# A change to a kernel

A Trainium2 kernel in raw Bass. Each change is traced through the code before it is run; then its result is given, and at the end why.

## The inputs

From the reference program:

~~~python
kernel_name = 'mk_adaln_d2_jaxref_r8_0a7223'
~~~

The reference program's inputs, by name, type and shape:

~~~text
L0_attn_x: float32 [4, 512, 256]
L0_attn_Wq: float32 [256, 256]
L0_attn_Wkv: float32 [32, 256]
L0_attn_Wo: float32 [256, 256]
L0_ffn_router_weight: float32 [64, 256]
L0_ffn_router_bias: float32 [64]
L0_ffn_expert_bias: float32 [64, 256]
L0_c: float32 [4, 256]
L0_wmod: float32 [256, 1536]
L1_attn_Wq: float32 [2048, 256]
L1_attn_Wk: float32 [2048, 256]
L1_attn_Wv: float32 [2048, 256]
L1_attn_Wo: float32 [256, 2048]
L1_attn_gq: float32 [128]
L1_attn_gk: float32 [128]
L1_ffn_lut: float32 [16]
L1_ffn_gate_idx: int32 [688, 256]
L1_ffn_up_idx: int32 [688, 256]
L1_ffn_down_idx: int32 [256, 688]
L1_c: float32 [4, 256]
L1_wmod: float32 [256, 1536]
~~~

## The kernel

This version passes the check below. Parts that the changes do not touch are left out, as marked.

~~~python
from contextlib import ExitStack
import concourse.bass as bass
from concourse import mybir
F32 = mybir.dt.float32
F32R = mybir.dt.float32r
BF16 = mybir.dt.bfloat16
I32 = mybir.dt.int32
ALU = mybir.AluOpType
ACT = mybir.ActivationFunctionType
AX = mybir.AxisListType
P = 128
NB = 4
SEQ = 512
QT = SEQ // P
D = 256
KT = D // P
# ... lines 17 to 19 left out
HG = 4
NG = NH // HG
ITEMS = HG * QT
ITEMS0 = NH * QT
NE = 64
TOPK = 8
INTER = 688
MT = -(-INTER // P)
LAST = INTER - (MT - 1) * P
LUT = 16
PIECE = INTER // 2
NMOD = 6
SA, CA, GA, SB, CB, GB = range(NMOD)
NEWTON = 3
NORM_PARTS = 5 + NEWTON
# ... lines 35 to 41 left out
SHIFT = SLOTS * HD0
UNITS = tuple((j, h, n) for j, n in enumerate((1, 1, 2, 4)) for h in range(0, HG, n))
GU = len(UNITS)
SLOTS0 = NG * GU
# ... lines 46 to 48 left out
ROWS0 = SHIFT + NMP
TURN = 16
# ... lines 51 to 58 stand in the diff
PT_TILES = PT_STEP * (QT - 1) + QT
SCORE_BANKS = (3, 4, 2)
class Chain:
    def __init__(self, eng, sem):
        self.eng, self.sem, self.base, self.n = eng, sem, 0, 0
    def begin(self, base):
        self.base, self.n = base, 0
    def mark(self, ins):
        self.n += 1
        ins.then_inc(self.sem, 1)
    def wait(self):
        self.eng.wait_ge(self.sem, self.base + self.n)
    def step(self, ins):
        self.mark(ins)
        self.wait()
# ... lines 74 to 79 left out
    ch.step(dve.scalar_tensor_tensor(out=t, in0=t, scalar=-0.5, in1=v, op0=ALU.mult, op1=ALU.mult))
    ch.mark(dve.scalar_tensor_tensor(out=y, in0=t, scalar=1.5, in1=y, op0=ALU.add, op1=ALU.mult))
def at(s, lag, length):
    return [(s - lag - b * SLOTS0, b) for b in range(NB) if 0 <= s - lag - b * SLOTS0 < length]
def f32(ap):
    return ap.bitcast(F32)
def build(nc, a, out):
# ... lines 87 to 91 left out
    wffn_saved = nc.dram_tensor("wffn_saved", (P, 2 * KT * INTER + MT * D), F32).ap()
    with ExitStack() as top:
# ... lines 94 to 98 left out
        def sb(stack, name, shape, dt=F32):
            return stack.enter_context(nc.sbuf_tensor(name, shape, dt))
        bank = [top.enter_context(nc.psum_tensor(f"bank{i}", [P, 512], F32)) for i in range(8)]
# ... lines 102 to 109 left out
        hN = sb(top, "hN", [P, QT, D])
        hH = sb(top, "hH", [P, KT, SEQ], F32R)
        hL = sb(top, "hL", [P, KT, SEQ], F32R)
# ... lines 113 to 121 left out
        ytmp = sb(top, "ytmp", [P, 2, D])
        lut1 = sb(top, "lut1", [P, LUT])
        s0 = ExitStack()
        wmod = sb(s0, "wmod", [P, 2, KT, NMOD * D])
        qhi = sb(s0, "qhi", [P, 2, SEQ], BF16)
        qmi = sb(s0, "qmi", [P, 2, SEQ], BF16)
        qlo = sb(s0, "qlo", [P, 2, SEQ], BF16)
        khi = sb(s0, "khi", [P, SEQ], BF16)
        kmi = sb(s0, "kmi", [P, SEQ], BF16)
        qst = sb(s0, "qst", [P, NH * SEQ], BF16)
        gate0 = sb(s0, "gate0", [P, 2, NB, D])
        gsign = sb(s0, "gsign", [P, D])
        gmag = sb(s0, "gmag", [P, D])
        grows = sb(s0, "grows", [P, D])
        gffn = sb(s0, "gffn", [2 * VW, 2 * D])
        gb64 = sb(s0, "gb64", [NE, NB, D])
# ... lines 138 to 143 stand in the diff
        hFA = sb(s0, "hFA", [P, KT, SEQ])
        W0N = D + P + HD0 + D + NE
# ... lines 146 to 152 left out
        kmask = sb(s0, "kmask", [P, 4])
        nmp = sb(s0, "nmp", [P, NMP, ITEMS], BF16)
        nmt = sb(s0, "nmt", [P, NMP * ITEMS], BF16)
        q32 = sb(s0, "q32", [P, KT, SEQ])
        klo = sb(s0, "klo", [P, SEQ])
        kst = sb(s0, "kst", [P, NB * SEQ], BF16)
# ... lines 159 to 162 left out
        oH0 = sb(s0, "oH0", [P, KT, SEQ], F32R)
        oL0 = sb(s0, "oL0", [P, KT, SEQ], F32R)
        lg = sb(s0, "lg", [P, QT, NE])
        ex = sb(s0, "ex", [P, QT, NE + 1])
        rest = sb(s0, "rest", [P, QT, NE])
        top8 = sb(s0, "top8", [P, QT, TOPK])
        rsm = sb(s0, "rsm", [P, 4, QT])
        wT = sb(s0, "wT", [NE + 1, SEQ])
# ... lines 171 to 176 stand in the diff
        wgH = sb(s1, "wgH", [P, 3 * KT, HG * HD1], F32R)
        wgL = sb(s1, "wgL", [P, 3 * KT, HG * HD1], F32R)
# ... lines 179 to 192 left out
        gacc = sb(sg1, "gacc", [P, PIECE])
# ... lines 194 to 198 left out
        wraw = sb(s1, "wraw", [P, max(INTER, MT * D // 2)])
# ... lines 200 to 208 left out
        def xb(b, t, n=1):
            return x[:, bass.ds(b * QT + t, n), :]
        cols = bank[4][:, 0:2 * 4 * KT * NB].rearrange("p (c i k b) -> p c i k b", c=2, i=4, k=KT)
        def gate(tile, kind, b):
            return tile[:, kind, bass.ds(b, 1), :]
        def mm3(pe, o, wH, wL, mH, mL, start, stop):
            pe.matmul(o, wL, mH, start=start, stop=False)
            pe.matmul(o, wH, mL, start=False, stop=False)
            return pe.matmul(o, wH, mH, start=False, stop=stop)
        class Norm:
# ... lines 219 to 222 left out
            def dve_part(self, part, dve, ch, b, tiles=QT, at=0, carry=False):
                v, t, y, nb = (self.small[:, i, at:at + tiles] for i in range(4))
                half = lambda i: slice(i * tiles // 2, (i + 1) * tiles // 2)
                if part < 2:
                    if carry:
                        vector_carrier(dve)
                    for i in range(tiles)[half(part)]:
                        last = dve.bn_stats(stats[:, i, :], xb(b, i))
                    ch.mark(last)
                elif part == 2:
                    ch.wait()
                    if carry:
                        vector_carrier(dve)
                    for i in range(tiles):
                        last = dve.bn_aggr(mv[:, i, :], stats[:, i, :])
                    ch.step(last)
                    ch.mark(dve.tensor_scalar(v, mv[:, 0:tiles, 1], EPS, None, ALU.add))
                elif part == 3:
                    ch.wait()
                    rsqrt_seed(dve, ch, y, t, v)
                elif part < 4 + NEWTON:
                    rsqrt_newton(dve, ch, y, t, v)
                else:
                    ch.wait()
                    dve.scalar_tensor_tensor(out=nb, in0=mv[:, 0:tiles, 0], scalar=-1.0, in1=y, op0=ALU.mult,
                                             op1=ALU.mult).then_inc(self.st, 1)
# ... lines 249 to 258 left out
            def pe(self, pe, b, first=6):
                pe.wait_ge(self.h, b + 1)
                for k in range(KT):
                    for t in range(QT):
                        last = pe.transpose(bank[first + k][:, t * P:(t + 1) * P], self.xn[:, t, k * P:(k + 1) * P],
                                            identf[:, :])
                    last.then_inc(self.tp, 1)
# ... lines 266 to 271 left out
            def act_high(self, act, b, high):
                for k in range(KT):
                    act.wait_ge(self.hm, b * KT + k + 1)
                    act.activation(high[:, k, :], self.hf[:, k, :], ACT.Copy).then_inc(self.hi, 1)
            def dve_low(self, dve, b, high, low):
                for k in range(KT):
                    dve.wait_ge(self.hi, b * KT + k + 1)
                    dve.tensor_tensor(low[:, k, :], self.hf[:, k, :], f32(high[:, k, :]), ALU.subtract).then_inc(self.lo, 1)
            def wait_turned(self, eng, b):
                eng.wait_ge(self.tp, (b + 1) * KT)
            def wait_read(self, eng, b):
# ... lines 283 to 288 stand in the diff
        norm_f1 = Norm("norm_f1", 3, hN, hF, sm)
        loaded_c, loaded_w0, loaded_x, loaded_idx, loaded_misc = map(
            sem, ("loaded_c", "loaded_w0", "loaded_x", "loaded_idx", "loaded_misc"))
        loaded_m0, loaded_m, loaded_x0, consts, q_hi, k_hi = map(
            sem, ("loaded_m0", "loaded_m", "loaded_x0", "consts", "q_hi", "k_hi"))
# ... lines 294 to 299 stand in the diff
        q_loaded = [sem(f"q_loaded{g}") for g in range(NG)]
        s0_pe, max0, nm_turned, nm_ready, st_pe, exp0, pv0, o_copied, o_turned, oev0 = map(
            sem, ("scores0", "max0", "negmax_turned", "negmax_ready", "scoresT0", "exp0",
                  "pv0", "o_copied", "o_turned", "o0_ready"))
        ot_pe, ot_hi, ot_lo, y0_pe = map(sem, ("oT_pe", "oT_hi", "oT_lo", "y0_pe"))
        r_pe, r_nmax, r_exp, r_w, r_tp, r_wT, r_y, r_read = map(
            sem, ("route_pe", "route_max", "route_exp", "route_w", "route_tp", "route_wT", "route_y", "route_read"))
        h1_stored = sem("h1_stored")
        gat, gat_dma = sem("gathered"), sem("gathered_dma")
# ... lines 309 to 318 left out
        f_loaded, f_zero, f_hi, f_lo = map(sem, ("f_loaded", "f_zero", "f_hi", "f_lo"))
        gu_pe, f_silu, f_h, f_hhi, f_hlo, y2_pe, x2_add, stored = map(
            sem, ("gateup_pe", "silu", "f_h", "f_h_hi", "f_h_lo", "y2_pe", "x2_added", "stored"))
        carriers = [0]
        def vector_carrier(dve):
            dve.memset(pad[:, carriers[0]:carriers[0] + 1], 0.0)
# ... lines 325 to 330 stand in the diff
            sp.dma_start(cT[:, :, :, :], a["cT"]).then_inc(loaded_c, 16)
            wm = [a[f"wmod{l}"].rearrange("(k p) n -> p k n", p=P) for l in range(2)]
            sp.dma_start(x[:, 0:QT, :], x_v[:, 0:QT, :]).then_inc(loaded_x0, 16)
            sp.dma_start(wmod[:, 0, :, 0:2 * D], wm[0][:, :, 0:2 * D]).then_inc(loaded_m0, 16)
            for name, cols in (("wq0", WQ), ("wk0", WK), ("wv0", WV), ("wo0", WO), ("wr", WR)):
                sp.dma_start(w0[:, :, cols], a[name].rearrange("(k p) n -> p k n", p=P)).then_inc(loaded_w0, 16)
            sp.dma_start(kmask[:, :], a["kmask"]).then_inc(loaded_misc, 16)
            sp.dma_start(wmod[:, 0, :, 2 * D:], wm[0][:, :, 2 * D:]).then_inc(loaded_m, 16)
            sp.dma_start(wmod[:, 1, :, :], wm[1]).then_inc(loaded_m, 16)
            sp.dma_start(x[:, QT:, :], x_v[:, QT:, :]).then_inc(loaded_x, 16)
            sp.dma_start(gqk[:, 0:2], a["gqk"]).then_inc(gqk_ready, 16)
# ... lines 342 to 349 stand in the diff
            def load_q(b, g):
                sp.wait_ge(q_stored, (b + 1) * KT * 3 * 16)
                if b:
                    sp.wait_ge(st_pe, (b - 1) * SLOTS0 + (g + 1) * GU)
                for s, part in enumerate(Q_SLOT):
                    sp.dma_start(qst[s * HD0:(s + 1) * HD0, g * HG * SEQ:(g + 1) * HG * SEQ].rearrange("d (h t) -> d h t", h=HG),
                                 q_parts[part].rearrange("(h d) t -> d h t", d=HD0)[:, g * HG:(g + 1) * HG, b * SEQ:(b + 1) * SEQ]
                                 ).then_inc(q_loaded[g], 16)
            def load_negmax(b, g):
                sp.wait_ge(nm_turned, b * NG + g + 1)
                rows = qst[SHIFT:ROWS0, g * HG * SEQ:(g + 1) * HG * SEQ].rearrange("p (i j q) -> p i j q", j=QT, q=VW)
# ... lines 361 to 410 left out
        def _(pool):
# ... lines 412 to 432 left out
            pool.dma_start(gb64[:, :, :].rearrange("p b d -> p (b d)"),
                           gates[GB0].to_broadcast([NE, NB * D])).then_inc(gates_loaded, 16)
            pool.dma_start(ebg[NE:NE + 1, :, :].rearrange("p b d -> p (b d)"), gates[GS0]).then_inc(gates_loaded, 16)
            for tile, i, kind in ((gate0, 0, GA0), (gate0, 1, GC0), (gate1, 0, GA1), (gate1, 1, GB1)):
                pool.dma_start(tile[:, i, :, :].rearrange("p b d -> p (b d)"),
                               gates[kind].to_broadcast([P, NB * D])).then_inc(gates_loaded, 16)
            pool.wait_ge(gates_loaded, 6 * 16)
# ... lines 440 to 445 stand in the diff
                ins.then_inc(gat, 1)
                pool.wait_ge(gat, n[0])
            pool.dma_start(lut1[:, :], a["lut"].to_broadcast([P, LUT])).then_inc(loaded_idx, 16)
            jobs = [(a[f"idx_{w}"][k * P:(k + 1) * P, o:o + PIECE], P, PIECE, n * KT * INTER + k * INTER + o)
                    for n, w in enumerate(("gate", "up")) for k in range(KT) for o in range(0, INTER, PIECE)]
            jobs += [(a["idx_down"][m * P:min((m + 1) * P, INTER), :], min(P, INTER - m * P), D, 2 * KT * INTER + m * D)
# ... lines 452 to 458 stand in the diff
                if i:
                    pool.wait_ge(gat_dma, i * 16)
                if rows < P:
                    link(pool.memset(gacc[:, 0:cols], 0.0))
                for j in range(LUT):
                    link(pool.tensor_scalar(tmp if j else acc, part, float(j), lut1[0:rows, j:j + 1],
# ... lines 465 to 471 stand in the diff
            pool.wait_ge(w1_lo, NG * (3 * KT + HG))
            pool.memset(f32(wguL[:, :, :, INTER:]), 0.0).then_inc(f_zero, 1)
            strips = [((w * KT + k) * INTER, wguH[:, w, k, 0:INTER], wguL[:, w, k, 0:INTER])
# ... lines 475 to 488 stand in the diff
                pool.tensor_tensor(lo, raw, f32(hi), ALU.subtract).then_inc(f_lo, 1)
        @block.scalar
        def _(act):
# ... lines 492 to 494 left out
            def copy_cols(first, last):
                for kind in range(2):
# ... lines 497 to 527 stand in the diff
            act.activation(w0H[:, :, :], w0[:, :, :], ACT.Copy).then_inc(w0_hi, 1)
            norm_a0.act_scale(act, 0, 1)
            act.wait_ge(cols_pe, 1)
            copy_cols(0, 1)
            for n in range(PRE):
                pre0(n, 0)
            norm_a0.wait_turned(act, 0)
            norm_a0.act_scale(act, 1, 2, QT)
            act.wait_ge(cols_pe, 2)
            copy_cols(1, 4)
# ... lines 538 to 581 stand in the diff
                    act.dma_start(h1_saved[b, :, KT * SEQ:], f32(low[:, :, :]).rearrange("p k t -> p (k t)")).then_inc(h1_stored, 16)
            def split_w1(g, first=0, last=3 * KT + HG):
# ... lines 584 to 587 left out
                    act.activation(wgH[:, c, :], wg[:, c, :], ACT.Copy).then_inc(w1_hi, 1)
                if last > 3 * KT:
# ... lines 590 to 596 stand in the diff
                    act.wait_ge(st_pe, b * SLOTS0 + i + 1)
                    if h == 0 and b * NG + g > 0:
# ... lines 599 to 602 left out
                for i, b in at(s, VALUE + 1, SLOTS0):
                    if i % GU == GU - 1:
                        g = i // GU
# ... lines 606 to 612 stand in the diff
                    after0(n, b)
# ... lines 614 to 686 left out
        def _(dve):
            chains = [Chain(dve, s) for s in dchain]
# ... lines 689 to 691 left out
            norm_a0.dve(dve, ch, 0)
            dve.wait_ge(w0_hi, 1)
# ... lines 694 to 726 stand in the diff
            norm_a0.dve(dve, ch, 1, (NB - 1) * QT, QT)
            dve.wait_ge(rows_pe, 2)
            raw = bank[5][:, 0:D]
            ch.step(dve.tensor_scalar(gsign[:, :], raw, 0.0, 2.0, ALU.is_ge, ALU.mult))
            ch.step(dve.tensor_scalar(gsign[:, :], gsign[:, :], -1.0, None, ALU.add))
            ch.step(dve.tensor_tensor(gmag[:, :], raw, gsign[:, :], ALU.mult))
            dve.scalar_tensor_tensor(out=grows[:, :], in0=gmag[:, :], scalar=0.25, in1=gsign[:, :], op0=ALU.max,
                                     op1=ALU.mult).then_inc(rows_ready, 1)
            dve.wait_ge(rows_ready, 1)
            gb = grows[VW:2 * VW, :]
            dve.scalar_tensor_tensor(out=gffn[VW:2 * VW, 0:D], in0=bank[3][VW:2 * VW, D:2 * D], scalar=1.0, in1=gb,
                                     op0=ALU.add, op1=ALU.mult).then_inc(rows_ready, 1)
            dve.tensor_tensor(gffn[VW:2 * VW, D:2 * D], bank[3][VW:2 * VW, 0:D], gb, ALU.mult).then_inc(rows_ready, 1)
# ... lines 740 to 807 stand in the diff
                    dve.wait_ge(w1_hi, g * (3 * KT + HG) + c + 1)
# ... lines 809 to 815 stand in the diff
                    w = (t + 1) * P
                    to = g * ITEMS + h * QT + t
                    dve.wait_ge(s0_pe, b * SLOTS0 + i + 1)
                    dve.tensor_reduce(negmax[:, to:to + (heads - 1) * QT + 1:QT],
                                      bank[S_BANKS[(b * SLOTS0 + i) % 3]][:, 0:heads * w].rearrange("p (h k) -> p h k", h=heads),
# ... lines 821 to 831 left out
                for i, b in at(s, VALUE + 2, SLOTS0):
                    if i % GU == GU - 1:
# ... lines 834 to 840 left out
                        dve.tensor_tensor(
# ... lines 842 to 848 stand in the diff
                    after0(n, b)
            ch = chains[3]
            def add_y1(it, b):
                for t2 in range(2):
                    dve.wait_ge(y1_pe, it * 2 + t2 + 1)
                    dve.tensor_tensor(ytmp[:, :, :], bank[5 + t2][:, :].rearrange("p (t d) -> p t d", d=D),
# ... lines 855 to 858 left out
            def round1(it, before, norm=False):
# ... lines 860 to 879 left out
                for u in range(2 * QT):
                    rows = qk[:, u // 2, u % 2, :].rearrange("p (h d) -> p h d", d=HD1)
# ... lines 882 to 947 left out
        def _(pe):
            def columns(first, last):
                for kind in range(2):
                    for i in range(first, last):
                        l, *cs = NORM_MODS[i]
                        c = cs[kind]
                        for m in range(KT):
                            for k in range(KT):
                                mm = pe.matmul(cols[:, kind, i, m, :], wmod[:, l, k, c * D + m * P:c * D + (m + 1) * P],
# ... lines 957 to 959 left out
            pe.wait_ge(silu_c, 1)
# ... lines 961 to 978 stand in the diff
                    for k in range(KT):
# ... lines 980 to 986 stand in the diff
                                   k == 0, k == KT - 1)
                    last.then_inc(qkv_pe, 1)
                    for t in range(QT):
                        rows = slice(t * P, (t + 1) * P)
                        for k in range(KT):
                            last = mm3(pe, bank[7][:, t * HD0:(t + 1) * HD0], hH2[:, k, rows], hL2[:, k, rows],
                                       w0H[:, k, WV], w0L[:, k, WV], k == 0, k == KT - 1)
                    last.then_inc(qkv_pe, 1)
# ... lines 995 to 998 left out
            for j, (l, c) in enumerate(((0, GA), (0, GB), (1, GA), (1, GB))):
                for k in range(KT):
                    last = pe.matmul(bank[5][j * VW:(j + 1) * VW, 0:D], sc[:, l, k, :], wmod[:, l, k, c * D:(c + 1) * D],
                                     start=(k == 0), stop=(k == KT - 1))
            last.then_inc(rows_pe, 1)
            for k in range(KT):
                last = pe.matmul(bank[3][VW:2 * VW, :], sc[:, 0, k, :], wmod[:, 0, k, SB * D:(CB + 1) * D],
# ... lines 1006 to 1050 stand in the diff
                    for t in range(QT):
# ... lines 1052 to 1063 stand in the diff
                    if i % GU == 0:
                        pe.wait_ge(nm_ready, (b * NG + g + 1) * QT * 16)
                    if b == i == 0:
                        pe.wait_ge(rows_ready, 3)
                    pe.wait_ge(exp0, max(b * SLOTS0 + i - 1, 0))
                    to = bank[2 + i % 2][:, 0:heads * w].rearrange("p (h q) -> p h q", h=heads)
# ... lines 1070 to 1073 left out
                for i, b in at(s, 0, SLOTS0):
# ... lines 1075 to 1084 left out
                    to = bank[S_BANKS[(b * SLOTS0 + i) % 3]][:, 0:heads * w].rearrange("p (h k) -> p h k", h=heads)
# ... lines 1086 to 1103 left out
                for i, b in at(s, VALUE + 2, SLOTS0):
                    if i % GU == GU - 1:
                        pe.wait_ge(o_copied, b * NG + i // GU + 1)
# ... lines 1107 to 1113 stand in the diff
                    after0(n, b)
            def out_proj1(it):
                for t in range(QT):
                    rows = slice(t * P, (t + 1) * P)
# ... lines 1118 to 1124 left out
            def round1(g, it, first):
# ... lines 1126 to 1128 left out
                for u in range(3 * QT):
# ... lines 1130 to 1134 left out
                    rows = slice(t * P, (t + 1) * P)
# ... lines 1136 to 1225 left out
    kmask = np.zeros((P, 4), np.float32)
    kmask[SHIFT:, 3] = 1
    for s, part in enumerate(K_SLOT):
# ... lines 1229 to 1260 left out
~~~

## The check

Each version is built for the chip and then run in the instruction-level simulator with its race detector on. The run must end, and the outputs must be finite and agree with the reference within bounds. A version can fail by a data race, a semaphore race, a deadlock, NaN or inf, wrong values, a read of memory that it has not written, or a refusal by the build. The simulator fills memory that was never written with NaN and refuses most reads of bytes that still belong to an earlier tile. The race detector takes semaphore waits and drains, with what follows from them, as order. Queue order serves between TensorE's matmuls and transposes, except in the row-tile case below; on another engine it does not order a compute instruction's write after an earlier compute instruction's read, whatever the distance. It also counts as data races, when nothing orders them, two engines on one PSUM bank and 32-partition quadrant, reads included; two matmuls from different row tiles of one tiling mode into one bank and quadrant; and two Pool instructions in which different Q7 cores both read or both write the same 16 partitions, the cores being counted from each operand's start partition. A wait on an engine's compute instruction covers its earlier compute instructions. Most reads of SBUF or PSUM bytes last written under another tensor's name are refused, padding included.

## Change 1, to the kernel above

~~~diff
--- before.py
+++ after.py
@@ -51,8 +51,10 @@
 S_BANKS = (0, 1, 4)
 VALUE = TURN + 2
 PRE = SLOTS0
+PRE_LAG = -PRE - 1
 AFTER = SLOTS0 + VALUE + 1
-CHAIN = 49
+CHAIN = 63
+Q_ORDER = (1, 0)
 VW = 32
 LAG1 = 3
 PT_STEP = QT - 1
@@ -138,6 +140,7 @@
         ebg = sb(s0, "ebg", [NE + 1, NB, D])
         cT = sb(s0, "cT", [P, 2, KT, NB])
         sc = sb(s0, "sc", [P, 2, KT, VW])
+        yg0 = sb(s0, "yg0", [P, 2, 2, D])
         ones = sb(s0, "ones", [P, P])
         smA = sb(s0, "smA", [P, 4, NB * QT])
         hA = sb(s0, "hA", [P, QT, D])
@@ -171,6 +174,7 @@
         pT0 = [probs] + [sb(s0, f"pT0_{j}", [P, HG, SEQ - j * P]) for j in range(1, QT)]
         wf = sb(s0, "wf", [P, KT * SEQ])
         wft = sb(s0, "wft", [P, KT * SEQ])
+        fH, fL = (wmod[:, 0, k, 0:KT * SEQ].bitcast(F32R).rearrange("p (k t) -> p k t", k=KT) for k in range(KT))
         hH2, hL2 = (w[:, 0:KT * SEQ].bitcast(F32R).rearrange("p (k t) -> p k t", k=KT) for w in (wf, wft))
         s0.close()
         s1 = ExitStack()
@@ -283,6 +287,8 @@
                 eng.wait_ge(self.hm, (b + 1) * KT)
             def wait_ready(self, eng, b):
                 eng.wait_ge(self.lo, (b + 1) * KT)
+        def f0_high_low(b):
+            return (fH, fL) if b + 1 < NB else (hH, hL)
         norm_a0 = Norm("norm_a0", 0, hA, hFA, smA)
         norm_f0 = Norm("norm_f0", 1, hN, hF, sm)
         norm_a1 = Norm("norm_a1", 2, hN, hF, sm)
@@ -294,6 +300,8 @@
         silu_c, cols_pe, cols_ready, rows_pe, rows_ready, gates_saved, gates_loaded, ebg_ready = map(
             sem, ("silu_c", "cols_pe", "cols_ready", "rows_pe", "rows_ready", "gates_saved", "gates_loaded", "ebg_ready"))
         w0_hi, w0_lo = sem("w0_hi"), sem("w0_lo")
+        y0_gated, x0_add, hn_gated, x0b_add, pool_chain = map(
+            sem, ("y0_gated", "x0_added", "hn_gated", "x0b_added", "pool_chain"))
         qkv_pe, q_scaled, q_split, q_stored, k_low, k_read, v_read = map(
             sem, ("qkv_pe", "q_scaled", "q_split", "q_stored", "k_low", "k_read", "v_read"))
         dchain = [sem(f"dve_chain{i}") for i in range(6)]
@@ -325,6 +333,26 @@
             carriers[0] += 1
         def tensor_carrier(pe, o):
             pe.matmul(o, identb[:, :], identb[:, :], start=True, stop=True)
+        def split_q(eng, ch, b, j):
+            m = Q_ORDER[j]
+            eng.wait_ge(q_hi, b * KT + j + 1)
+            ch.step(eng.tensor_tensor(q32[:, m, :], q32[:, m, :], qhi[:, m, :], ALU.subtract))
+            eng.wait_ge(q_stored, b * KT * 3 * 16)
+            eng.tensor_copy(qmi[:, m, :], q32[:, m, :]).then_inc(q_split, 1)
+            eng.wait_ge(q_split, (b * KT + j) * 2 + 1)
+            eng.tensor_tensor(qlo[:, m, :], q32[:, m, :], qmi[:, m, :], ALU.subtract).then_inc(q_split, 1)
+        def select_k(eng, ch, b):
+            eng.wait_ge(k_low, b + 1)
+            if b == 0:
+                eng.wait_ge(loaded_misc, 48)
+            ch.step(eng.tensor_copy(kmi[:, :], klo[:, :]))
+            ch.step(eng.tensor_tensor(klo[:, :], klo[:, :], kmi[:, :], ALU.subtract))
+        def place_k(eng, ch, b):
+            ch.step(eng.tensor_scalar(klo[:, :], klo[:, :], kmask[:, 2:3], kmask[:, 3:4], ALU.mult, ALU.add))
+            ch.step(eng.scalar_tensor_tensor(out=klo[:, :], in0=kmi[:, :], scalar=kmask[:, 1:2], in1=klo[:, :],
+                                             op0=ALU.mult, op1=ALU.add))
+            eng.scalar_tensor_tensor(out=kst[:, b * SEQ:(b + 1) * SEQ], in0=khi[:, :], scalar=kmask[:, 0:1],
+                                     in1=klo[:, :], op0=ALU.mult, op1=ALU.add).then_inc(k_read, 1)
         block = top.enter_context(nc.Block())
         @block.sync
         def _(sp):
@@ -342,8 +370,8 @@
             sp.dma_start(ebias[:, :], a["ebias"]).then_inc(loaded_misc, 16)
             sp.dma_start(rbias[:, :], a["rbias"].to_broadcast([P, NE])).then_inc(loaded_misc, 16)
             def store_q(b):
-                for m in range(KT):
-                    sp.wait_ge(q_split, (b * KT + m + 1) * 2)
+                for j, m in enumerate(Q_ORDER):
+                    sp.wait_ge(q_split, (b * KT + j + 1) * 2)
                     for i, part in enumerate((qhi, qmi, qlo)):
                         sp.dma_start(q_parts[i, m * P:(m + 1) * P, b * SEQ:(b + 1) * SEQ],
                                      part[:, m, :]).then_inc(q_stored, 16)
@@ -440,6 +468,34 @@
             pool.wait_ge(loaded_misc, 48)
             pool.tensor_tensor(ebg[0:NE, :, :], ebias[:, :].rearrange("p (one d) -> p one d", one=1).to_broadcast([NE, NB, D]),
                                gb64[:, :, :], ALU.mult).then_inc(ebg_ready, 1)
+            ch_pool = Chain(pool, pool_chain)
+            def pre0(n, b):
+                if n in (9, 10):
+                    split_q(pool, ch_pool, b, n - 9)
+                elif n == 13:
+                    select_k(pool, ch_pool, b)
+                    place_k(pool, ch_pool, b)
+            def after0(n, b):
+                if n == 12:
+                    for t2 in range(2):
+                        pool.wait_ge(y0_gated, b * 2 + t2 + 1)
+                        pool.tensor_tensor(xb(b, 2 * t2, 2), xb(b, 2 * t2, 2), yg0[:, t2, :, :], ALU.add).then_inc(x0_add, 1)
+                elif n == 25:
+                    norm_f0.wait_turned(pool, b)
+                    for t2 in range(2):
+                        rows = hN[:, 2 * t2:2 * t2 + 2, :]
+                        pool.tensor_tensor(rows, rows, gate(gate0, 1, b).to_broadcast([P, 2, D]), ALU.mult).then_inc(hn_gated, 1)
+                elif n == 43:
+                    for t2 in range(2):
+                        pool.wait_ge(r_read, b * 2 + t2 + 1)
+                        x2 = xb(b, 2 * t2, 2)
+                        pool.tensor_tensor(x2, x2, hN[:, 2 * t2:2 * t2 + 2, :], ALU.add).then_inc(x0b_add, 1)
+            for s in range(-1, (NB - 1) * SLOTS0 + AFTER + CHAIN):
+                for n, b in at(s, PRE_LAG, PRE):
+                    if b:
+                        pre0(n, b)
+                for n, b in at(s, AFTER, CHAIN):
+                    after0(n, b)
             n = [0]
             def link(ins):
                 n[0] += 1
@@ -452,7 +508,7 @@
                      for m in range(MT)]
             pool.wait_ge(norm_a1.lo, NB * KT)
             pool.wait_ge(h1_stored, NB * 32)
-            for i, (src, rows, cols, at) in enumerate(jobs):
+            for i, (src, rows, cols, to) in enumerate(jobs):
                 part, acc, tmp = gidx[0:rows, 0:cols], gacc[0:rows, 0:cols], gtmp[0:rows, 0:cols]
                 pool.dma_start(part, src).then_inc(loaded_idx, 16)
                 pool.wait_ge(loaded_idx, (i + 2) * 16)
@@ -465,7 +521,7 @@
                                             ALU.is_equal, ALU.mult))
                     if j:
                         link(pool.tensor_tensor(acc, acc, tmp, ALU.add))
-                pool.dma_start(wffn_saved[:, at:at + cols], gacc[:, 0:cols]).then_inc(gat_dma, 16)
+                pool.dma_start(wffn_saved[:, to:to + cols], gacc[:, 0:cols]).then_inc(gat_dma, 16)
             pool.wait_ge(h1_stored, NB * 32)
             pool.wait_ge(gat_dma, len(jobs) * 16)
             pool.memset(f32(wguH[:, :, :, INTER:]), 0.0).then_inc(f_zero, 1)
@@ -475,14 +531,14 @@
                       for w in range(2) for k in range(KT)]
             strips += [(2 * KT * INTER + j * (MT * D // 2), wdH[:, j * MT // 2:(j + 1) * MT // 2, :],
                         wdL[:, j * MT // 2:(j + 1) * MT // 2, :]) for j in range(2)]
-            for i, (at, hi, lo) in enumerate(strips):
+            for i, (frm, hi, lo) in enumerate(strips):
                 cols = INTER if i < 2 * KT else MT * D // 2
                 raw = wraw[:, 0:cols]
                 if i >= 2 * KT:
                     raw = raw.rearrange("p (m n) -> p m n", n=D)
                 if i:
                     pool.wait_ge(f_lo, i)
-                pool.dma_start(wraw[:, 0:cols], wffn_saved[:, at:at + cols]).then_inc(f_loaded, 16)
+                pool.dma_start(wraw[:, 0:cols], wffn_saved[:, frm:frm + cols]).then_inc(f_loaded, 16)
                 pool.wait_ge(f_loaded, (i + 1) * 16)
                 pool.tensor_copy(hi, raw).then_inc(f_hi, 1)
                 pool.wait_ge(f_hi, i + 1)
@@ -497,31 +553,32 @@
                     act.activation(modc[:, kind, first:last, :, :], cols[:, kind, first:last, :, :], ACT.Copy,
                                    bias=1.0 - kind).then_inc(cols_ready, 1)
             def pre0(n, b):
-                if n == 2:
+                if n == 1:
                     if b:
                         norm_a0.wait_ready(act, b - 1)
                     else:
                         act.wait_ge(cols_ready, 2)
                     norm_a0.act_mod(act, b)
-                elif n == 3:
+                elif n == 2:
                     act.wait_ge(qkv_pe, b * (KT + 2))
                     norm_a0.act_high(act, b, hH2)
-                elif n in (13, 14):
-                    m = n - 13
-                    act.wait_ge(qkv_pe, b * (KT + 2) + m + 1)
+                elif n in (8, 9):
+                    j = n - 8
+                    m = Q_ORDER[j]
+                    act.wait_ge(qkv_pe, b * (KT + 2) + j + 1)
                     act.wait_ge(q_split, b * KT * 2)
                     act.activation(q32[:, m, :], bank[6 + m][:, :], ACT.Copy, scale=HD0 ** -0.5).then_inc(q_scaled, 1)
-                    act.wait_ge(q_scaled, b * KT + m + 1)
+                    act.wait_ge(q_scaled, b * KT + j + 1)
                     act.wait_ge(q_stored, b * KT * 3 * 16)
                     act.activation(qhi[:, m, :], q32[:, m, :], ACT.Copy).then_inc(q_hi, 1)
-                elif n == 16:
+                elif n == 12:
                     act.wait_ge(qkv_pe, b * (KT + 2) + KT + 1)
                     act.wait_ge(k_read, b)
                     act.activation(khi[:, :], bank[6][:, :], ACT.Copy).then_inc(k_hi, 1)
                     act.wait_ge(qkv_pe, (b + 1) * (KT + 2))
                     act.activation(vS[:, b * QT:(b + 1) * QT, 0:HD0],
                                    bank[7][:, 0:QT * HD0].rearrange("p (t d) -> p t d", d=HD0), ACT.Copy).then_inc(v_read, 1)
-                elif n == 35 and 0 < b < NB - 1:
+                elif n == 20 and 0 < b < NB - 1:
                     norm_a0.wait_turned(act, b)
                     norm_a0.act_scale(act, b + 1, 2, (b + 1) * QT)
             act.wait_ge(loaded_w0, 5 * 16)
@@ -538,44 +595,49 @@
             act.wait_ge(cols_ready, 4)
             def after0(n, b):
                 last = b == NB - 1
-                if n == 3:
+                if n == 4:
                     act.wait_ge(y0_pe, b * 2)
                     for k in range(KT):
                         act.wait_ge(ot_pe, b * KT + k + 1)
                         act.activation(oH0[:, k, :], bank[6 + k][:, :], ACT.Copy).then_inc(ot_hi, 1)
-                elif n == 14:
+                elif n == 18:
                     if b:
                         norm_a1.wait_turned(act, b - 1)
                     norm_f0.act_scale(act, b, b + 1)
-                elif n == 17:
+                elif n == 22:
                     if b:
                         norm_a1.wait_ready(act, b - 1)
+                    else:
+                        act.wait_ge(rows_pe, 2)
                     norm_f0.act_mod(act, b)
-                elif n == 18:
-                    act.wait_ge(h1_stored, b * 32)
-                    norm_f0.act_high(act, b, hH)
-                elif n == 19 and last:
+                elif n == 23:
+                    if b:
+                        act.wait_ge(r_pe, b)
+                    if last:
+                        act.wait_ge(h1_stored, b * 32)
+                    norm_f0.act_high(act, b, f0_high_low(b)[0])
+                elif n == 27 and last:
                     split_w1(0, 0, 3 * KT)
-                elif n == 25:
+                elif n == 31:
                     act.wait_ge(r_nmax, b + 1)
                     for t in range(QT):
                         act.activation(ex[:, t, 0:NE], lg[:, t, :], ACT.Exp, bias=rsm[:, 0, t:t + 1],
                                        accum_out=rsm[:, 1, t:t + 1]).then_inc(r_exp, 1)
-                elif n == 33:
+                elif n == 39:
                     act.wait_ge(r_tp, b + 1)
                     act.activation(wT[:, :], bank[7][0:NE + 1, :], ACT.Copy).then_inc(r_wT, 1)
-                elif n == 34 and last:
+                elif n == 45 and last:
                     split_w1(0, 3 * KT, 3 * KT + HG)
-                elif n == 42:
+                elif n == 53:
                     norm_a1.act_scale(act, b, b + 1)
-                elif n == 45:
+                elif n == 58:
                     norm_f0.wait_ready(act, b)
                     norm_a1.act_mod(act, b)
-                elif n == 46:
+                elif n == 59:
                     if not last:
-                        act.wait_ge(r_pe, b + 1)
+                        act.wait_ge(h1_stored, b * 32)
                     norm_a1.act_high(act, b, hH2 if last else hH)
-                elif n == 48:
+                elif n == 62:
                     norm_a1.wait_ready(act, b)
                     high, low = (hH2, hL2) if last else (hH, hL)
                     act.dma_start(h1_saved[b, :, 0:KT * SEQ], f32(high[:, :, :]).rearrange("p k t -> p (k t)")).then_inc(h1_stored, 16)
@@ -590,7 +652,7 @@
                     act.wait_ge(y1_pe, g * NB * 2)
                 for c in range(max(first, 3 * KT), last):
                     act.activation(woH[:, c - 3 * KT, :], wo[:, c - 3 * KT, :], ACT.Copy).then_inc(w1_hi, 1)
-            for s in range((NB - 1) * SLOTS0 + AFTER + CHAIN):
+            for s in range(-1, (NB - 1) * SLOTS0 + AFTER + CHAIN):
                 for i, b in at(s, TURN, SLOTS0):
                     g, (k, h, heads) = i // GU, UNITS[i % GU]
                     w = SEQ - k * P
@@ -606,7 +668,7 @@
                         act.wait_ge(pv0, (b * NG + g + 1) * QT)
                         act.wait_ge(o_turned, b * NG + g)
                         act.activation(oRaw[:, :], bank[5][:, :], ACT.Copy).then_inc(o_copied, 1)
-                for n, b in at(s, -PRE, PRE):
+                for n, b in at(s, PRE_LAG, PRE):
                     if b:
                         pre0(n, b)
                 for n, b in at(s, AFTER, CHAIN):
@@ -694,33 +756,18 @@
             dve.tensor_tensor(w0L[:, :, :], w0[:, :, :], f32(w0H[:, :, :]), ALU.subtract).then_inc(w0_lo, 1)
             ch_pre, ch_nm, ch_after = chains[1], chains[4], chains[2]
             def pre0(n, b):
-                ch = ch_pre
-                if n == 4:
+                if n == 3:
                     dve.wait_ge(qkv_pe, b * (KT + 2))
                     norm_a0.dve_low(dve, b, hH2, hL2)
-                elif n in (14, 15):
-                    m = n - 14
-                    dve.wait_ge(q_hi, b * KT + m + 1)
-                    ch.step(dve.tensor_tensor(q32[:, m, :], q32[:, m, :], qhi[:, m, :], ALU.subtract))
-                    dve.wait_ge(q_stored, b * KT * 3 * 16)
-                    dve.tensor_copy(qmi[:, m, :], q32[:, m, :]).then_inc(q_split, 1)
-                    dve.wait_ge(q_split, (b * KT + m) * 2 + 1)
-                    dve.tensor_tensor(qlo[:, m, :], q32[:, m, :], qmi[:, m, :], ALU.subtract).then_inc(q_split, 1)
-                elif n == 16:
+                elif n in (9, 10) and b == 0:
+                    split_q(dve, ch_pre, b, n - 9)
+                elif n == 12:
                     dve.wait_ge(k_hi, b + 1)
+                    dve.wait_ge(k_read, b)
                     dve.tensor_tensor(klo[:, :], bank[6][:, :], khi[:, :], ALU.subtract).then_inc(k_low, 1)
-                elif n == 17:
-                    dve.wait_ge(k_low, b + 1)
-                    if b == 0:
-                        dve.wait_ge(loaded_misc, 48)
-                    ch.step(dve.tensor_copy(kmi[:, :], klo[:, :]))
-                    ch.step(dve.tensor_tensor(klo[:, :], klo[:, :], kmi[:, :], ALU.subtract))
-                elif n == 18:
-                    ch.step(dve.tensor_scalar(klo[:, :], klo[:, :], kmask[:, 2:3], kmask[:, 3:4], ALU.mult, ALU.add))
-                    ch.step(dve.scalar_tensor_tensor(out=klo[:, :], in0=kmi[:, :], scalar=kmask[:, 1:2], in1=klo[:, :],
-                                                     op0=ALU.mult, op1=ALU.add))
-                    dve.scalar_tensor_tensor(out=kst[:, b * SEQ:(b + 1) * SEQ], in0=khi[:, :], scalar=kmask[:, 0:1],
-                                             in1=klo[:, :], op0=ALU.mult, op1=ALU.add).then_inc(k_read, 1)
+                elif n == 13 and b == 0:
+                    select_k(dve, ch_pre, b)
+                    place_k(dve, ch_pre, b)
             for n in range(PRE):
                 pre0(n, 0)
             dve.wait_ge(loaded_x, 16)
@@ -740,68 +787,81 @@
             def after0(n, b):
                 ch = ch_after
                 last = b == NB - 1
-                if n == 4:
-                    for k in range(KT):
-                        dve.wait_ge(ot_hi, b * KT + k + 1)
-                        dve.tensor_tensor(oL0[:, k, :], bank[6 + k][:, :], f32(oH0[:, k, :]), ALU.subtract).then_inc(ot_lo, 1)
-                elif n in (8, 9):
-                    t2 = n - 8
+                if n in (5, 6):
+                    k = n - 5
+                    dve.wait_ge(ot_hi, b * KT + k + 1)
+                    dve.tensor_tensor(oL0[:, k, :], bank[6 + k][:, :], f32(oH0[:, k, :]), ALU.subtract).then_inc(ot_lo, 1)
+                elif n in (10, 11):
+                    t2 = n - 10
                     dve.wait_ge(gates_loaded, 6 * 16)
                     dve.wait_ge(y0_pe, b * 2 + t2 + 1)
-                    ch.step(dve.tensor_tensor(ytmp[:, :, :], bank[6 + t2][:, :].rearrange("p (t d) -> p t d", d=D),
-                                              gate(gate0, 0, b).to_broadcast([P, 2, D]), ALU.mult))
-                    ch.step(dve.tensor_tensor(xb(b, 2 * t2, 2), xb(b, 2 * t2, 2), ytmp[:, :, :], ALU.add))
-                elif n in (10, 11, 12, 13):
-                    for part in (2 * (n - 10), 2 * (n - 10) + 1):
+                    dve.wait_ge(x0_add, b * 2)
+                    dve.tensor_tensor(yg0[:, t2, :, :], bank[6 + t2][:, :].rearrange("p (t d) -> p t d", d=D),
+                                      gate(gate0, 0, b).to_broadcast([P, 2, D]), ALU.mult).then_inc(y0_gated, 1)
+                elif n in (13, 14):
+                    dve.wait_ge(x0_add, b * 2 + n - 12)
+                    norm_f0.dve_part(n - 13, dve, ch, b)
+                elif n == 15:
+                    if b:
+                        dve.wait_ge(norm_a1.h, b)
+                    norm_f0.dve_part(2, dve, ch, b)
+                elif n == 16:
+                    norm_f0.dve_part(3, dve, ch, b)
+                    norm_f0.dve_part(4, dve, ch, b)
+                elif n == 17:
+                    for part in range(5, NORM_PARTS):
                         norm_f0.dve_part(part, dve, ch, b)
-                elif n == 19:
-                    norm_f0.dve_low(dve, b, hH, hL)
-                elif n in (20, 21):
-                    rows = hN[:, 2 * (n - 20):2 * (n - 20) + 2, :]
-                    ch.mark(dve.tensor_tensor(rows, rows, gate(gate0, 1, b).to_broadcast([P, 2, D]), ALU.mult))
                 elif n == 24:
+                    norm_f0.dve_low(dve, b, *f0_high_low(b))
+                elif n == 30:
                     dve.wait_ge(r_pe, b + 1)
                     ch.step(dve.tensor_tensor(lg[:, :, :], bank[6][:, 0:QT * NE].rearrange("p (t e) -> p t e", e=NE),
                                               rbias[:, :].rearrange("p (one e) -> p one e", one=1).to_broadcast([P, QT, NE]), ALU.add))
                     dve.tensor_reduce(rsm[:, 0, :], lg[:, :, :], AX.X, ALU.max, negate=True).then_inc(r_nmax, 1)
-                elif n == 27:
+                elif n == 33:
                     dve.wait_ge(r_exp, (b + 1) * QT)
                     for t in range(QT):
                         last_max = dve.max(top8[:, t, :], ex[:, t, 0:NE])
                     ch.step(last_max)
-                elif n == 28:
+                elif n == 34:
                     for t in range(QT):
                         last_rest = dve.match_replace(rest[:, t, :], top8[:, t, :], ex[:, t, 0:NE], 0.0)
                     ch.step(last_rest)
                     ch.mark(dve.tensor_tensor(ex[:, :, 0:NE], ex[:, :, 0:NE], rest[:, :, :], ALU.subtract))
-                elif n == 29:
+                elif n == 35:
                     ch.mark(dve.reciprocal(rsm[:, 2, :], rsm[:, 1, :]))
                     ch.wait()
                     ch.step(dve.tensor_reduce(ex[:, :, NE], ex[:, :, 0:NE], AX.X, ALU.add))
                     dve.tensor_tensor(ex[:, :, :], ex[:, :, :], rsm[:, 2, :].rearrange("p (t one) -> p t one", one=1).to_broadcast([P, QT, NE + 1]),
                                       ALU.mult).then_inc(r_w, 1)
-                elif n == 30 and last:
+                elif n == 36 and last:
                     split_w1(0, slice(0, 3 * KT))
-                elif n == 36:
+                elif n in (41, 42):
+                    t2 = n - 41
                     dve.wait_ge(r_y, b + 1)
                     dve.wait_ge(r_w, b + 1)
-                    for t in range(QT):
-                        y = bank[6 + t // 2][:, (t % 2) * D:(t % 2 + 1) * D]
+                    dve.wait_ge(hn_gated, b * 2 + t2 + 1)
+                    for t in (2 * t2, 2 * t2 + 1):
+                        y = bank[6 + t2][:, (t % 2) * D:(t % 2 + 1) * D]
                         last_y = dve.scalar_tensor_tensor(out=hN[:, t, :], in0=hN[:, t, :], scalar=ex[:, t, NE:NE + 1], in1=y,
                                                           op0=ALU.mult, op1=ALU.add)
                     last_y.then_inc(r_read, 1)
-                elif n == 37:
-                    dve.wait_ge(r_read, b + 1)
-                    for t2 in range(2):
-                        x2 = xb(b, 2 * t2, 2)
-                        ch.mark(dve.tensor_tensor(x2, x2, hN[:, 2 * t2:2 * t2 + 2, :], ALU.add))
-                    ch.wait()
-                elif n in (38, 39, 40, 41):
-                    for part in (2 * (n - 38), 2 * (n - 38) + 1):
-                        norm_a1.dve_part(part, dve, ch, b)
-                elif n == 43 and last:
+                elif n in (45, 46):
+                    dve.wait_ge(x0b_add, b * 2 + n - 44)
+                    norm_a1.dve_part(n - 45, dve, ch, b)
+                elif n == 47:
+                    norm_a1.dve_part(2, dve, ch, b)
+                elif n == 48:
+                    norm_a1.dve_part(3, dve, ch, b)
+                    norm_a1.dve_part(4, dve, ch, b)
+                elif n == 51:
+                    norm_a1.dve_part(5, dve, ch, b)
+                elif n == 52:
+                    norm_a1.dve_part(6, dve, ch, b)
+                    norm_a1.dve_part(7, dve, ch, b)
+                elif n == 50 and last:
                     split_w1(0, slice(3 * KT, 3 * KT + HG))
-                elif n == 47:
+                elif n == 60:
                     norm_a1.dve_low(dve, b, *((hH2, hL2) if last else (hH, hL)))
             def split_w1(g, which):
                 for c in range(3 * KT + HG)[which]:
@@ -809,7 +869,7 @@
                     whole, hi, lo = (w[:, c, :] for w in (wg, wgH, wgL)) if c < 3 * KT else (
                         w[:, c - 3 * KT, :] for w in (wo, woH, woL))
                     dve.tensor_tensor(lo, whole, f32(hi), ALU.subtract).then_inc(w1_lo, 1)
-            for s in range((NB - 1) * SLOTS0 + AFTER + CHAIN):
+            for s in range(-1, (NB - 1) * SLOTS0 + AFTER + CHAIN):
                 for i, b in at(s, 0, SLOTS0):
                     g, (j, h, heads) = i // GU, UNITS[i % GU]
                     t = QT - 1 - j
@@ -842,7 +902,7 @@
                             oTok[:, :, g * HG * HD0:(g + 1) * HG * HD0].rearrange("p t (h d) -> p t h d", d=HD0),
                             pv[:, :, :, 0:HD0], rsum0_t[:, :, :, :].to_broadcast([P, QT, HG, HD0]),
                             ALU.mult).then_inc(oev0, 1)
-                for n, b in at(s, -PRE, PRE):
+                for n, b in at(s, PRE_LAG, PRE):
                     if b:
                         pre0(n, b)
                 for n, b in at(s, AFTER, CHAIN):
@@ -961,18 +1021,18 @@
             pe.wait_ge(loaded_m0, 16)
             columns(0, 1)
             def pre0(n, b):
-                if n == 1:
+                if n == 0:
                     if b:
                         pe.wait_ge(k_low, b)
                         pe.wait_ge(v_read, b)
                     if b >= 3:
+                        norm_f0.wait_read(pe, b - 3)
+                    norm_a0.pe(pe, b)
+                elif n in (6, 8):
+                    m = Q_ORDER[n // 2 - 3]
+                    norm_a0.wait_ready(pe, b)
+                    if b >= 3 and m == 0:
                         pe.wait_ge(r_nmax, b - 2)
-                    norm_a0.pe(pe, b)
-                elif n in (12, 13):
-                    m = n - 12
-                    norm_a0.wait_ready(pe, b)
-                    if b >= 3:
-                        pe.wait_ge(r_read, b - 2)
                     if b == 0:
                         pe.wait_ge(w0_lo, 1)
                     w = slice(m * P, (m + 1) * P)
@@ -980,7 +1040,7 @@
                         last = mm3(pe, bank[6 + m][:, :], w0H[:, k, w], w0L[:, k, w], hH2[:, k, :], hL2[:, k, :],
                                    k == 0, k == KT - 1)
                     last.then_inc(qkv_pe, 1)
-                elif n == 15:
+                elif n == 11:
                     pe.wait_ge(q_scaled, (b + 1) * KT)
                     for k in range(KT):
                         last = mm3(pe, bank[6][:, :], w0H[:, k, WK], w0L[:, k, WK], hH2[:, k, :], hL2[:, k, :],
@@ -1006,45 +1066,52 @@
                                  start=(k == 0), stop=(k == KT - 1))
             last.then_inc(rows_pe, 1)
             def after0(n, b):
-                if n == 2:
+                if n == 3:
                     pe.wait_ge(oev0, (b + 1) * NG)
-                    if b + 2 < NB:
-                        pe.wait_ge(k_low, b + 3)
-                        pe.wait_ge(v_read, b + 3)
                     if b:
-                        norm_a1.wait_read(pe, b - 1)
+                        pe.wait_ge(r_read, b * 2)
+                    else:
+                        pe.wait_ge(k_low, 3)
+                        pe.wait_ge(v_read, 3)
                     for k in range(KT):
                         for t in range(QT):
                             last = pe.transpose(bank[6 + k][:, t * P:(t + 1) * P], oTok[:, t, k * P:(k + 1) * P], identf[:, :])
                         last.then_inc(ot_pe, 1)
-                elif n in (6, 7):
+                elif n in (8, 9):
                     pe.wait_ge(ot_lo, (b + 1) * KT)
-                    for t in (2 * (n - 6), 2 * (n - 6) + 1):
+                    for t in (2 * (n - 8), 2 * (n - 8) + 1):
                         rows = slice(t * P, (t + 1) * P)
                         for k in range(KT):
                             last = mm3(pe, bank[6 + t // 2][:, (t % 2) * D:(t % 2 + 1) * D], oH0[:, k, rows], oL0[:, k, rows],
                                        w0H[:, k, WO], w0L[:, k, WO], k == 0, k == KT - 1)
                     last.then_inc(y0_pe, 1)
-                elif n == 16:
+                elif n == 21:
+                    if b:
+                        norm_a1.wait_read(pe, b - 1)
                     norm_f0.pe(pe, b)
-                elif n in (22, 23):
+                elif n in (28, 29):
                     norm_f0.wait_ready(pe, b)
-                    for t in (2 * (n - 22), 2 * (n - 22) + 1):
+                    if n == 28 and b + 3 < NB:
+                        norm_a0.wait_read(pe, b + 3)
+                    high, low = f0_high_low(b)
+                    for t in (2 * (n - 28), 2 * (n - 28) + 1):
                         rows = slice(t * P, (t + 1) * P)
                         for k in range(KT):
-                            last = mm3(pe, bank[6][:, t * NE:(t + 1) * NE], hH[:, k, rows], hL[:, k, rows],
+                            last = mm3(pe, bank[6][:, t * NE:(t + 1) * NE], high[:, k, rows], low[:, k, rows],
                                        w0H[:, k, WR], w0L[:, k, WR], k == 0, k == KT - 1)
-                    if n == 23:
+                    if n == 29:
                         last.then_inc(r_pe, 1)
-                elif n == 32:
+                elif n == 38:
                     pe.wait_ge(r_w, b + 1)
                     if b + 3 < NB:
-                        norm_a0.wait_read(pe, b + 3)
+                        pe.wait_ge(v_read, b + 4)
                     for t in range(QT):
                         last = pe.transpose(bank[7][0:NE + 1, t * P:(t + 1) * P], ex[:, t, :], identf[:, :])
                     last.then_inc(r_tp, 1)
-                elif n == 35:
+                elif n == 40:
                     pe.wait_ge(r_wT, b + 1)
+                    if b + 3 < NB:
+                        pe.wait_ge(k_low, b + 4)
                     if b == 0:
                         pe.wait_ge(gates_loaded, 6 * 16)
                         pe.wait_ge(ebg_ready, 1)
@@ -1052,12 +1119,11 @@
                         last = pe.matmul(bank[6 + t // 2][:, (t % 2) * D:(t % 2 + 1) * D], wT[:, t * P:(t + 1) * P], ebg[:, b, :],
                                          start=True, stop=True)
                     last.then_inc(r_y, 1)
-                elif n == 44:
-                    if b + 3 < NB:
-                        pe.wait_ge(k_low, b + 4)
-                        pe.wait_ge(v_read, b + 4)
+                elif n == 57:
+                    if b + 1 < NB:
+                        pe.wait_ge(y0_gated, (b + 2) * 2)
                     norm_a1.pe(pe, b)
-            for s in range((NB - 1) * SLOTS0 + AFTER + CHAIN):
+            for s in range(-1, (NB - 1) * SLOTS0 + AFTER + CHAIN):
                 for i, b in at(s, TURN, SLOTS0):
                     g, (k, h, heads) = i // GU, UNITS[i % GU]
                     w = SEQ - k * P
@@ -1107,7 +1173,7 @@
                         for t in range(QT):
                             last = pe.transpose(bank[5][:, t * P:(t + 1) * P], oRaw[:, t * P:(t + 1) * P], identf[:, :])
                         last.then_inc(o_turned, 1)
-                for n, b in at(s, -PRE, PRE):
+                for n, b in at(s, PRE_LAG, PRE):
                     if b:
                         pre0(n, b)
                 for n, b in at(s, AFTER, CHAIN):
~~~

### Trace

1. Hunks in order.
 - Constants: `PRE_LAG = -PRE - 1`, `CHAIN = 63`, `Q_ORDER = (1, 0)`.
 - New `yg0`, 2·2·256·4 = 4096 B in `s0`. New views `fH`, `fL` on `wmod[:, 0, k, 0:1024]`, with `f0_high_low`.
 - Five new semaphores; helpers `split_q`, `select_k`, `place_k`; `store_q` follows `Q_ORDER`.
 - Pool gains a `pre0`/`after0` loop; its variables named `at` become `to` and `frm`.
 - ScalarE, VectorE and TensorE stages are renumbered, with new waits on banks 6 and 7.
 - All loops start at s = -1.

2. Slot arithmetic. `UNITS` gives 4+4+2+1 = 11, so GU = 11. The old `n == 35` inside `PRE` demands SLOTS0 > 35; with HG = 4, NG = 4 fits, so SLOTS0 = 44, VALUE = 18, AFTER = 63. `pre0` for batch B at index p runs at s = 44(B-1)+p-1, so B=1, p=0 is s = -1, the new start. `after0` for b, n runs at s = 63+44b+n; the last is 63+132+62 = 257 and the range ends at 258. At s = -1, b = 0 would give n = 44, excluded. Stage n of b coincides with p = n+20 of B = b+2, or p = n-24 of B = b+3.

3. Name shadowing: would `at(s, PRE_LAG, PRE)` in Pool hit a local? Both loop targets were renamed, so the module function is reached. `n = [0]` comes after the loop. Closed.

4. Who writes `fH`? `wmod` is [P,2,2,1536], and 1024 columns fit. TensorE reads `wmod` up to the second `last.then_inc(rows_pe, 1)`. For b = 0 ScalarE runs `act.wait_ge(rows_pe, 2)` at n=22 and writes at n=23; VectorE writes `fL` after `self.hi`. The readers use the same tensor's name. For b = 1 and 2 `act.wait_ge(r_pe, b)` covers the previous router reads.

5. `s1` starts where `s0` starts, so do `wgH` and `wgL` lie on `wmod`? They are the first `s1` tensors, hence on `wmod`, with `wgH` on `fH`/`fL`. `split_w1(0, 0, 3 * KT)` writes `wgH` in batch 3 at n=27; ScalarE waited for `r_pe` ≥ 3 at n=23, so batch 2's router has read. Batch 3 itself uses `hH`, `hL`. VectorE writes `wgL` at n=36, after `r_pe` ≥ 4 at n=30. The overlap is harmless.

6. `hH` in batch 3: ScalarE waits for `h1_stored` ≥ 96. The third pair of stores is issued at b=2, n=62, s = 213; the wait is at s = 218. No cycle. At n=59, b=2 the wait is 64, issued at s = 169. Batches 0 to 2 now route from `fH` and `fL`, and batch 3's norm_a1 uses `hH2`, so dropping `act.wait_ge(r_pe, b + 1)` exposes nothing.

7. Banks 6 and 7 through one period.
 - p0, norm_a0: waits for `k_low`, `v_read` ≥ B, and for B=3 `norm_f0.wait_read(pe, 0)`, which ScalarE meets at s = 85, before s = 87.
 - p4–5, router b=0 in bank 6: `norm_a0.wait_read(pe, 3)`.
 - p6, q half 1 in bank 7: follows `norm_a0.wait_ready`; the router never uses bank 7. p8, half 0 in bank 6: `r_nmax` ≥ B-2 = 1.
 - p11, K and V: `q_scaled` ≥ 2(B+1).
 - p14, bank 7: `v_read` ≥ b+4. p16, both banks: `r_wT` and `k_low` ≥ b+4.
 - p23, oT: `r_read` ≥ 2b, or for b=0 `k_low` and `v_read` ≥ 3 (K of B=2, s = 55 against 66).
 - p28–29, y0: `ot_lo`.
 - p33, norm_a1: `y0_gated` ≥ 2(b+2), VectorE's n=11 of b+1 at s = 118+44b, before 120+44b.
 - p41, norm_f0: `norm_a1.wait_read(pe, b - 1)`.
 The Trainium skill's PSUM page says two engines on one bank and quadrant collide, reads included; every handover here carries a wait.

8. ScalarE and VectorE on bank 6 at p12: VectorE waits for `k_hi` first, then ScalarE reads only bank 7. Separate banks.

9. Do `q_split` and `k_read` race, with VectorE counting for b=0 and Pool later? Batch 0 leaves `q_split` at 4. Pool's first increment needs `q_hi` ≥ 3, which ScalarE raises only after `q_split` ≥ 4. Pool's waits are then 5 and 7, each after its own ordered increment. For `k_read`, Pool needs `k_low` ≥ 2, and VectorE raises that after `k_read` ≥ 1. Ordered.

10. Pool write after read. In `select_k`/`place_k` every reuse of `klo` and `kmi` passes a `ch.step`; the last read, for `kst`, increments `k_read`, awaited before `klo` and `khi` are rewritten. `qmi` and `qlo` wait for `q_stored`. The VectorE page's stated warning about unfenced read-after-write therefore has no target. All new Pool operands are SBUF, as the PSUM page's GpSimd rule requires: VectorE takes bank 6 into `klo` and banks 6/7 into `yg0`.

11. `x` and `hN`. Pool's n=12 waits for `y0_gated`; VectorE had waited for `loaded_x`. VectorE n=13 wants `x0_add` ≥ 2b+1, n=14 wants 2b+2, matching tile halves. Pool n=25 waits for `tp`, so `hN` has been read. VectorE n=41 waits for `hn_gated`; Pool n=43 for `r_read`, now two per batch. norm_a1 waits for `x0b_add`, and its `st` orders ScalarE's rewrite of `hN`. `yg0` reuse waits for `x0_add` ≥ 2b; each half is written whole before being read.

12. Shared `sm`, `mv`, `stats`: norm_f0 of b+1 (n 13–17) falls at n 57–61 of b, after norm_a1's 45–52. `dve.wait_ge(norm_a1.h, b)` guards `sm`; `stats` is guarded by the `ch.step` after `bn_aggr`. `hF` waits for `norm_a1.wait_ready`.

13. Deadlock in Pool's order: per period n=25 at p1, q at p9–10, k at p13, n=43 at p19, n=12 at p32. The producers stand at p41 of the period before, p8–9, p12, p17–18 and p30–31. All are earlier, so no cycle forms.

14. Left out: `oTok`'s rewrite wait, the score waits on `k_read`, and which other `s1` tensors overlap the `s0` tensors that `yg0` moves by 4 KiB. The space total cannot be formed. `scalar_tensor_tensor` on Pool is new; the Trainium skill does not say whether that engine takes it.

15. Forecast: no printed line leaves an access unordered. The riskiest new access is `fH` over `wmod` and under `wgH`, closed by `act.wait_ge(rows_pe, 2)` and `act.wait_ge(r_pe, b)`. A pass is expected, with residual risk in the Pool operation and the shifted layout.

Verdict before the run: it passes the check (chance of passing: 77 in 100).

### Result

The version was refused by the build.

~~~text
ValueError: I-490: Engine Pool is invalid for TensorScalarPtr instruction. Must be DVE. A scalar_tensor_tensor runs only on the Vector engine (DVE), and the compiler refuses the program. Use nc.vector.scalar_tensor_tensor
  line 438, in build: @block.gpsimd
  line 496, in _: pre0(n, b)
  line 477, in pre0: place_k(pool, ch_pool, b)
  line 352, in place_k: ch.step(eng.scalar_tensor_tensor(out=klo[:, :], in0=kmi[:, :], scalar=kmask[:, 1:2], in1=klo[:, :],
~~~

## Trying a fix

The message refuses `scalar_tensor_tensor` on Pool: build line 352, reached through `pre0` at line 477 and the call at line 496. Pool's loop takes batches with `b` nonzero, so n = 13 of batch 1 calls `place_k(pool, ch_pool, b)`, whose `klo` and `kst` lines both use that operation. Moving K placement from VectorE to Pool set it off; step 14 left the operation open and step 15 still forecast a pass. The second call, for `kst`, would be refused next. The two-scalar `tensor_scalar` just before was not the refused call. Each fused operation needs a masked product and an addition that Pool can run. Splitting inside `place_k` serves both calls and keeps the move; in-place products need no new tensor, but need a chain wait before each dependent read.

~~~diff
--- before.py
+++ after.py
@@ -350,8 +350,8 @@
         def place_k(eng, ch, b):
             ch.step(eng.tensor_scalar(klo[:, :], klo[:, :], kmask[:, 2:3], kmask[:, 3:4], ALU.mult, ALU.add))
-            ch.step(eng.scalar_tensor_tensor(out=klo[:, :], in0=kmi[:, :], scalar=kmask[:, 1:2], in1=klo[:, :],
-                                             op0=ALU.mult, op1=ALU.add))
-            eng.scalar_tensor_tensor(out=kst[:, b * SEQ:(b + 1) * SEQ], in0=khi[:, :], scalar=kmask[:, 0:1],
-                                     in1=klo[:, :], op0=ALU.mult, op1=ALU.add).then_inc(k_read, 1)
+            ch.step(eng.tensor_scalar(kmi[:, :], kmi[:, :], kmask[:, 1:2], None, ALU.mult))
+            ch.step(eng.tensor_tensor(klo[:, :], klo[:, :], kmi[:, :], ALU.add))
+            ch.step(eng.tensor_scalar(khi[:, :], khi[:, :], kmask[:, 0:1], None, ALU.mult))
+            eng.tensor_tensor(kst[:, b * SEQ:(b + 1) * SEQ], khi[:, :], klo[:, :], ALU.add).then_inc(k_read, 1)
         block = top.enter_context(nc.Block())
         @block.sync
~~~

Both refused operations are gone. `select_k` waits for its last read of `kmi`; `k_low` puts VectorE's read of `khi` before the new write, and `k_read` still guards ScalarE's and VectorE's rewrites. Masks are likely 0 or 1, so the BF16 products stay exact. No tensor is added, and chain counts follow `step`. The build stopped inside Pool's block, so later stages and left-out overlaps remain untested; a hidden race is the main risk. Chance of passing: 76 in 100.

The patched version was refused by the build.

~~~text
DOES NOT COMPILE: [INTERNAL_ERROR] [NCC_INLA001] Unhandled exception with message: === BIR verification failed ===
Reason: Instruction output is consumed by FP32r matmult I-7292 but is not rounded to FP32r
Instruction: I-54
Opcode: DMACopy
Instruction Source: (DMACopy: I-54)Source Kernel "kernel:"File "kernel.py",line 362
Output index: 0
Argument AP:
Access Pattern: [[6144,128],[1536,2],[1,512]]
Offset: 0
Memory Location: {wmod}@SB<0,71520>(128x24576)#Internal DebugInfo: <wmod||[128, 2, 2, 1536]>
[cut]
~~~

### A second try, on top of the first

The Pool refusal is gone; a second fault that it hid now shows. The printed part of the cut message names DMACopy I-54, with pattern [1536,2],[1,512] at offset 0 of `wmod`. That is the load of `wmod[:, 0, :, 0:2 * D]`, written as plain F32. The added views `fH` and `fL` read the same tensor as F32R in matmuls, I-7292 among them, so the verifier wants every such writer rounded; step 4 did not check this. Later loads of `wmod` would break the same rule. A host is needed whose printed writers all round. `oH0` and `oL0` are F32R, have the right shape, and are free between y0 at n = 9 and the next batch's n = 4, which is n = 48. New tensors could exceed SBUF.

~~~diff
--- before.py
+++ after.py
@@ -175,5 +175,4 @@
         wf = sb(s0, "wf", [P, KT * SEQ])
         wft = sb(s0, "wft", [P, KT * SEQ])
-        fH, fL = (wmod[:, 0, k, 0:KT * SEQ].bitcast(F32R).rearrange("p (k t) -> p k t", k=KT) for k in range(KT))
         hH2, hL2 = (w[:, 0:KT * SEQ].bitcast(F32R).rearrange("p (k t) -> p k t", k=KT) for w in (wf, wft))
         s0.close()
@@ -289,5 +288,5 @@
                 eng.wait_ge(self.lo, (b + 1) * KT)
         def f0_high_low(b):
-            return (fH, fL) if b + 1 < NB else (hH, hL)
+            return (oH0, oL0) if b + 1 < NB else (hH, hL)
         norm_a0 = Norm("norm_a0", 0, hA, hFA, smA)
         norm_f0 = Norm("norm_f0", 1, hN, hF, sm)
~~~

`wmod` is no longer an F32R operand, and `oH0` and `oL0` are written as F32R. ScalarE reaches n = 23 after norm_f0's turns, which TensorE issues after y0. Its next rewrite at n = 4 waits for `ot_pe`, raised after the router's matmuls; VectorE follows through `ot_hi`. Batch 3 keeps `hH` and `hL`. The count of SBUF bytes is unchanged. The `rows_pe` wait stays, harmless. Races in left-out lines remain the risk. Chance of passing: 77 in 100.

The patched version passed the check.

The pass confirms both repairs together: the K placement runs unfused on Pool, and the early routers read `oH0` and `oL0`; it was not run on a chip. The faults are cured. Given up are two fused operations, for VectorE's batch 0 too. `act.wait_ge(rows_pe, 2)` now guards no `fH` and could go, though that was not tried. Two points of the tries rest on left-out lines: that ScalarE reaches n = 23 after norm_f0's turns (`act_mod`), and that the masks are 0 or 1; the run bears them out only by its race check and by outputs within bounds. "Later loads of `wmod` would break the same rule" was untested; the load of `wmod[:, 0, :, 2 * D:]` reaches columns 512 to 1023 of both views.

## Why change 1 failed

The first rule comes from the message: "A scalar_tensor_tensor runs only on the Vector engine (DVE)". Before the change these operations stood in VectorE's `pre0` at `n == 18`, issued as `dve.scalar_tensor_tensor`, and that protected them. The `tensor_scalar` with two `kmask` columns is not forbidden: the patched version keeps it on Pool for batches 1 to 3.

The second rule comes from the second message: an instruction whose output the build counts as consumed by an FP32r matmul must write it rounded to FP32r. The build counted the load I-54 although `act_high` and `dve_low` rewrite all of `fH` and `fL` as F32R before the routers read them, so a later rounded write does not excuse an earlier plain one. A `bitcast` does not round what a plain F32 load wrote, and no semaphore wait answers the rule. Before the change the early routers read `hH` and `hL`, which are declared F32R and written by ScalarE's and VectorE's split in that type.

On a chip. The build refuses this version, so no program exists and nothing reaches a chip.

The trace in hindsight. Step 10 is true as worded but stopped short, and step 15's forecast of a pass was false. Step 10 closed Pool's new operations with "All new Pool operands are SBUF", which tests the memory and assumes that the engine takes the operation. Step 14 did name the place, "`scalar_tensor_tensor` on Pool is new", but step 15 left it as residual risk.

Step 15 called `fH` over `wmod` the riskiest new access and held it closed by two waits. The place was right, but order was all that the two waits could close: steps 4 and 5 tested order, names and overlap, but not whether every writer of the bytes under an F32R view, the loads included, rounds.

The printed code held a warning for each. Every printed `scalar_tensor_tensor` of the earlier kernel is issued on `dve`. `wmod` is filled by plain F32 loads, while `wf` and `wft`, which carry the similar views `hH2` and `hL2`, have no printed load.

A recount of steps 2, 7 and 13 agrees with the code: `norm_f0.wait_read(pe, 0)` is met at s = 63 + 22 = 85, before s = 87. The orderings that the trace closed could run only in the patched version, where those on `fH` and `fL` had gone with the views.

To carry over. When a change moves VectorE operations to Pool, through a helper that takes the engine or otherwise, check each operation's legality on Pool as well as its operands' memory: a `scalar_tensor_tensor` must stay on VectorE or be split, although a `tensor_scalar` with pointer scalars, such as the `ALU.mult` and `ALU.add` one here, may move. When an F32R view is laid over an older tensor for matmuls, check that the loads of kernel inputs which fill that tensor round, those that are later overwritten included, not only that they are ordered.
